# A change to a kernel

A Trainium2 kernel in raw Bass. Each change is traced through the code before it is run; then its result is given, and at the end why.

## The inputs

The reference program's inputs, by name, type and shape:

~~~text
x: float32 [1536, 512]
src: int32 [26112]
dst: int32 [26112]
edge_type_2: int32 [26112]
edge_weight: float32 [26112]
L0_gnn_img_feats: float32 [64, 36, 1024]
L0_gnn_Wf: float32 [512, 256]
L0_gnn_bf: float32 [256]
L0_gnn_Wi: float32 [1024, 256]
L0_gnn_bi: float32 [256]
L0_gnn_Wa: float32 [256, 1]
L0_gnn_ba: float32 [1]
L0_gnn_Wn: float32 [512, 512]
L0_gnn_bn: float32 [512]
L0_gnn_Wim: float32 [1024, 512]
L0_gnn_bim: float32 [512]
L0_gnn_Wap: float32 [1024, 512]
L0_gnn_bap: float32 [512]
L1_gnn_basis1: float32 [30, 512, 512]
L1_gnn_att1: float32 [2, 30]
L1_gnn_gate_w1: float32 [2, 512, 1]
L1_gnn_root1: float32 [512, 512]
L1_gnn_bias1: float32 [512]
L1_gnn_basis2: float32 [30, 512, 512]
L1_gnn_att2: float32 [2, 30]
L1_gnn_gate_w2: float32 [2, 512, 1]
L1_gnn_root2: float32 [512, 512]
L1_gnn_bias2: float32 [512]
L2_gnn_W1: float32 [512, 512]
L2_gnn_b1: float32 [512]
L2_gnn_Ws: float32 [4, 512, 512]
L2_gnn_bs: float32 [4, 512]
L2_gnn_eps: float32 [5]
L3_gnn_weight: float32 [512, 512]
L3_gnn_bias: float32 [512]
~~~

## The kernel

This version passes the check below. Parts that the changes do not touch are left out, as marked.

~~~python
import concourse.bass as bass
from concourse import mybir
from contextlib import ExitStack
F32, F16, BF16 = mybir.dt.float32, mybir.dt.float16, mybir.dt.bfloat16
I32 = mybir.dt.int32
ALU, ACT, AX = mybir.AluOpType, mybir.ActivationFunctionType, mybir.AxisListType
P = 128
N, D = 1536, 512
NT = N // P
E = 26112
ET = E // P
EC = ET + 4
ER = ET // 2
W = 16
NW = N // W
STEP = 3
SLOTS = 5
MOST = ET
TW = W * 2 * NT
AWW = W * NT
REL = 4
RING = 3
CHUNKS_OF = {1: 8, 2: 8, 3: 4, 4: 4, 5: 4, 6: 4, 7: 4, 8: 0}
V_OF = {1: 0, 3: 1, 4: 2, 5: 3, 6: 4, 7: 5}
NORM_OF = {0: 0, 2: 1, 7: 2, 8: 3}
R_OF = {n: r for r, n in NORM_OF.items()}
BB_COUNT = {3: 2, 4: 2, 5: 3, 6: 3, 7: 4, 8: 4}
MEASURED = (0, 2, 4, 5, 6, 7)
N_SMALL = 7 + 4
LO_BY = 4096.0
RG, PJ = 36, 256
FAR = 1000.0
def tick(r, i):
    return NT * r + i + 1
def program(nc, ins, out):
    with ExitStack() as ctx:
        def sb(name, shape, dt):
            return ctx.enter_context(nc.sbuf_tensor(name, shape, dt))
        def sem(name):
            return ctx.enter_context(nc.semaphore(name))
        adj = sb("adj", [P, 3, NT, N], F16)
        hs = sb("hs", [P, 2, 2, NT, D], F16)
        xt = sb("xt", [P, NT, 4, P], F32)
        ident = sb("ident", [P, P], F32)
        ident16 = sb("ident16", [P, P], F16)
        psum = ctx.enter_context(nc.psum_tensor("psum", [P, 8, 512], F32))
# ... lines 47 to 50 left out
        ones = sb("ones", [P, P], BF16)
        img_t = sb("img_t", [P, 8, RG], F32)
        one_pad = sb("one_pad", [P, 64], F32)
        wa = sb("wa", [P, 2], F32)
        bcols = sb("bcols", [P, 2, 4], F32)
        pbias = sb("pbias", [P, 2, RG], F32)
        bcol = sb("bcol", [P, 8], F32)
        norm2 = sb("norm2", [P, NT], F32)
        sm = sb("sm", [P, 2, NT], F32)
# ... lines 60 to 70 left out
        def part(buf, byte, shape, dt=F32):
            n = 1
            for d in shape:
                n *= d
            v = buf[:, byte // 2:(byte + n * 4) // 2].bitcast(dt)
            if len(shape) == 1:
                return v
            names = "abcd"[:len(shape)]
            return v.rearrange(f"p ({' '.join(names)}) -> p {' '.join(names)}", **{k: n_ for k, n_ in zip(names, shape)})
        H1 = 2 * NT * D * 2
        wt = part(hflat, 0, [4, D])
        wbm = part(hflat, 8192, [4, D])
        wi = part(hflat, 16384, [8, PJ])
        wn_t = part(hflat, 16384, [4, D])
        x_first = part(hflat, H1, [NT, D])
        proj = part(hflat, H1, [2, N])
        att_t = proj[:, 0, :]
        logit_t = proj[:, 1, :]
        g2 = part(hflat, H1 + 18432, [D])
        g_t = part(hflat, H1 + 20480, [4, RG])
        att = part(hflat, H1 + 22528, [NT, RG])
        first_st = part(hflat, H1 + 24256, [5, NT])
        moments = first_st[:, 0:2, :].rearrange("p a t -> p (a t)").rearrange("p (t a) -> p t a", a=2)
        img = ua[:, :, :].rearrange("p a n -> p (a n)")
        wf = wb[:, 0, :, 0:PJ]
        X_GROUPS = ((0, 4), (4, 7), (7, NT))
        X_ORDER = (9, 10, 11, 0, 1, 2, 3, 4, 5, 6, 7, 8)
        def x_group(i):
            return 0 if i < 4 else 1 if i < 7 else 2
        adj_flat = [adj[:, m, :, :].rearrange("p j n -> p (j n)") for m in range(3)]
        LOGIT = (2, 3, 7)
        LOTS = 3 * 9
        second = part(adj_flat[2], 0, [4, 512])
        halves_at = [[part(adj_flat[2], 8192, [4, 512])], [part(hflat, H1 + 12288, [3, 512]), part(adj_flat[2], 16384, [1, 512])]]
        def first_of(n, g):
            return halves_at[n % 2][0][:, g, :] if n % 2 == 0 or g < 3 else halves_at[1][1][:, 0, :]
        squares8 = adj_flat[2][:, 0:8 * D].bitcast(BF16).rearrange("p (c n) -> p c n", c=8)
        squares4 = img.bitcast(BF16).rearrange("p (c n) -> p c n", c=4)
        wim = part(adj_flat[2], 18432, [8, D])
        wb_top = part(adj_flat[2], 18432 + 4096, [4, D])
        bap = part(adj_flat[2], 34816, [D])
        TS_HALF = 18432 // 2
# ... lines 113 to 119 left out
        def squares_of(r):
            v = ua[:, :, :] if r - 1 in NORM_OF else kits[kit_of[r - 1]]["yb"]
            return v.bitcast(BF16)[:, :, 0:D]
        sup = part(hflat, 0, [NT, D])
        aw = part(adj[:, 1:3, :, :].rearrange("p m j n -> p (m j n)"), 0, [NT, N])
        xs_dram = [nc.dram_tensor(f"x{k}_scratch", [N, D], F32, kind="Internal").ap() for k in range(3)]
        as_dram = nc.dram_tensor("as_scratch", [P, NT * N], F16, kind="Internal").ap()
        ts_dram = nc.dram_tensor("ts_scratch", [P, NT * N], F16, kind="Internal").ap()
        wc_dram = [nc.dram_tensor(f"comb{k}_scratch", [8, P, D], F32, kind="Internal").ap() for k in range(2)]
        aw_dram = nc.dram_tensor("aw_scratch", [P, NT, N], F32, kind="Internal").ap()
        flat = hs[:, :, :, :, :].rearrange("p a b c d -> p (a b c d)")
        at = 0
        def lay(n, dt, shape_str=None, **kw):
            nonlocal at
            size = n * (2 if dt in (F16, BF16) else 4) // 2
            v = flat[:, at:at + size]
            at += size
            if dt != F16:
                v = v.bitcast(dt)
            return v.rearrange(shape_str, **kw) if shape_str else v
# ... lines 140 to 148 left out
        FAR_CHUNKS = 52
        def basis_of(n):
            return (n + 1) % 4 if n < FAR_CHUNKS else (n + 1) % 2
        def nth_of(n):
            return len([m for m in range(n + 1) if basis_of(m) == basis_of(n)])
        def follower(n):
            return min([m for m in range(n + 1, 64) if basis_of(m) == basis_of(n)], default=None)
# ... lines 156 to 174 left out
        LOOPED = SLOTS - 1
        def static_slots(w):
            return 2 * (w % 2), 2 * (w % 2) + 1
        spare = wb[:, :, :, :].rearrange("p a b n -> p (a b n)")[:, 2 * NT * P:2 * NT * P + 2 * D].rearrange("p (k n) -> p k n", k=2)
        mixed = [ua[:, 0, :], ua[:, 1, :], spare[:, 0, :], spare[:, 1, :]]
        typed = wb[:, :, :, :].rearrange("p a b n -> p (a b n)").bitcast(F16)[:, 0:2 * 2 * NT * P].rearrange("p (k m j d) -> p k m j d", k=2, m=2, j=NT)
        assert 2 * at <= H1 + 7 * 2048
        c_ready = sem("c_ready")
        edges_in = sem("edges_in")
# ... lines 184 to 198 left out
        dve_done = sem("dve_done")
        weights = {k: sem("in_" + k) for k in ("wf", "wi", "img", "wim", "small", "wn", "wt", "wbm", "bap", "ts_a", "ts_b", "ts_in", "root", "l1a", "l1b", "aw", "att", "as_out", "as_in")}
        gin_in = [sem(f"gin_in{k}") for k in range(6)]
        bias_in = {}
        x_in = [sem(f"x_in{k}") for k in range(NT // 3)]
        tiny = sem("tiny_ready")
        U_BANK = (2, 3, 6)
        x_ps, x_cp, x_sq = sem("x_ps"), sem("x_cp"), sem("x_sq")
        proj_ps, proj_cp = sem("proj_ps"), sem("proj_cp")
        imgt_ps, imgt_cp, ip_ps, pb_ready = sem("imgt_ps"), sem("imgt_cp"), sem("ip_ps"), sem("pbias_ready")
        ip_cp, ipt_ps, g_ps, g_cp = sem("ip_cp"), sem("ipt_ps"), sem("g_ps"), sem("g_cp")
        first_ready, second_ready, first_scaled, halves_ready, halves_used = [sem(x) for x in (
            "first_ready", "second_ready", "first_scaled", "halves_ready", "halves_used")]
# ... lines 212 to 238 left out
        FOLD_BANK = (4, 5, 6)
        U0_BANK = (4, 5, 6, 1)
        PROJ_BANK = (0, 4, 0)
        STD_GROUPS = ((0, 8), (8, 9), (9, 10), (10, 11), (11, 12))
        STD_AT = (0, 5, 7, 9, 11)
        NORMAL_AT = {8: (0,), 10: (1,), 11: (2, 3)}
        BACK_FIRST = {9: 2, 10: 5, 11: 8}
        BACK_LAST = {8: (0, 1), 9: (3, 4), 10: (6, 7), 11: (9,)}
        def std_tick(n, i):
            return len(STD_GROUPS) + tick(n - 1, i)
        def group_of(i):
            return [k for k, (a, b) in enumerate(STD_GROUPS) if a <= i < b][0]
        block = ctx.enter_context(nc.Block())
        BLOCKS = N // P
        PER = P // W
        CH = 2 * 32
# ... lines 255 to 269 left out
        def evicted(w):
            return win_free[w % RING], w // RING + 2
        def staged_again(s):
            return lot_of[("turn", s - 2, 5)] + 1
        def leaves(n):
            kind, a, q = side[n]
            return kind == "turn" or q % 2 == 1
        def bank_of(n):
            kind, a, q = side[n]
            if kind == "basis":
                return 7
            return 6 + q % 2 if a == BLOCKS - 1 else 6
        def side_copied(n):
            return len([m for m in range(n + 1) if leaves(m)])
        def last_in_bank(n):
            return max([m for m in range(n) if leaves(m) and bank_of(m) == bank_of(n)], default=None)
# ... lines 286 to 288 left out
        FIRST_BITS, STEPS_BITS = ET.bit_length(), MOST.bit_length()
        PACKED = ((NW * MOST) << (FIRST_BITS + STEPS_BITS)) + (ET << STEPS_BITS) + MOST
        def unpack(v):
            why = "packed from values within these bounds"
            return (nc.s_assert_within((v >> STEPS_BITS) & ((1 << FIRST_BITS) - 1), 0, ET - 1, skip_runtime_bounds_check_because=why),
                    nc.s_assert_within(v & ((1 << STEPS_BITS) - 1), 1, MOST, skip_runtime_bounds_check_because=why),
                    nc.s_assert_within(v >> (FIRST_BITS + STEPS_BITS), 0, NW * MOST, skip_runtime_bounds_check_because=why))
        @block.sync
        def _(sp):
# ... lines 298 to 300 left out
            def load_chunk(n):
                l, c = n // (CH // 2), n % (CH // 2)
                c = c // 2 + 16 * (c % 2)
                sp.dma_start(basis[basis_of(n)][0:120, :], bases[l][:, c * (4 * D):(c + 1) * (4 * D)]).then_inc(basis_in[basis_of(n)], 16)
# ... lines 305 to 310 left out
            small = [
                (bcol[:, 0:2], ins["L0_gnn_bf"].rearrange("(k p) -> p k", p=P)),
                (bcol[:, 2:4], ins["L0_gnn_bi"].rearrange("(k p) -> p k", p=P)),
                (bcol[:, 4:5], ins["L0_gnn_ba"].unsqueeze(0).broadcast_to([P, 1])),
                (wa[:, :], ins["L0_gnn_Wa"].rearrange("(k p) o -> p (k o)", p=P)),
                (epsc[:, 0:5], ins["L2_gnn_eps"].unsqueeze(0).broadcast_to([P, 5])),
                (bcols[:, 0, :], ins["L0_gnn_bn"].rearrange("(k p) -> p k", p=P)),
                (bcols[:, 1, :], ins["L0_gnn_bim"].rearrange("(k p) -> p k", p=P)),
            ]
            for l in range(2):
# ... lines 321 to 323 left out
            FIRST_SMALL = 8
            def x_load(g):
                a, b = X_GROUPS[g]
                sp.dma_start(x_first[:, a:b, :], ins["x"][P * a:P * b, :].rearrange("(k p) d -> p k d", p=P)).then_inc(x_in[g], 16)
            for n in range(CH):
# ... lines 329 to 332 left out
                if FIRST_SMALL <= n < FIRST_SMALL + N_SMALL:
                    to, of = small[n - FIRST_SMALL]
                    sp.dma_start(to, of, allow_slow_non_contiguous=True).then_inc(weights["small"], 16)
                if follower(n):
                    sp.wait_ge(side_ps, lot + 1)
# ... lines 338 to 347 left out
            def x_tile(src, i):
                return src[P * i:P * i + P, :]
# ... lines 350 to 354 left out
            for k in range(4):
                sp.wait_ge(comb_out[k], 64 * 9)
            sp.dma_start(img[0:RG, :], ins["L0_gnn_img_feats"][0]).then_inc(weights["img"], 16)
            sp.dma_start(wi, ins["L0_gnn_Wi"].rearrange("(k p) n -> p k n", p=P)).then_inc(weights["wi"], 16)
            sp.dma_start(wb[:, 1, :, :], ins["L0_gnn_Wn"].rearrange("(k p) n -> p k n", p=P)).then_inc(weights["wn"], 16)
            sp.wait_ge(side_out, side_copied(len(side) - 1))
# ... lines 361 to 364 left out
            sp.wait_ge(weights["ts_b"], 16)
            sp.dma_start(wim, ins["L0_gnn_Wim"].rearrange("(k p) n -> p k n", p=P)).then_inc(weights["wim"], 16)
            sp.dma_start(wbm, wap[1]).then_inc(weights["wbm"], 16)
            sp.dma_start(bap[0:RG, :], ins["L0_gnn_bap"].unsqueeze(0).broadcast_to([RG, D])).then_inc(weights["bap"], 16)
            def bias(slot, k, of):
                sp.dma_start(kits[k]["bb"][:, slot, :], of.unsqueeze(0).broadcast_to([P, D])).then_inc(bb_in[slot], 16)
            def norm_tiles(n, k, src, dst, early=None):
                for i in range(NT + 2):
                    if i == 2 and early:
                        early()
                    if i < NT:
                        if i >= 2:
                            sp.wait_ge(var_ready, tick(n, i - 2))
                        sp.dma_start(kits[k]["xin"][:, i % 2, :], x_tile(src, i)).then_inc(res_in[i % 2], 16)
                    if i >= 2:
                        sp.wait_ge(y_ready, tick(n, i - 2))
                        sp.dma_start(x_tile(dst, i - 2), kits[k]["yb"][:, i % 2, :]).then_inc(y_out[i % 2], 16)
            def relation(l, t):
                sp.dma_start(wb[:, t, :, :], wc_dram[l][4 * t:4 * t + 4].rearrange("j p o -> p j o")).then_inc(weights["l1" + "ab"[l]], 16)
            def roots(l):
                sp.dma_start(root, ins[f"L1_gnn_root{l + 1}"].rearrange("(k p) n -> p k n", p=P)).then_inc(weights["root"], 16)
            def first_load(i):
                if i >= 2:
                    sp.wait_ge(var_ready, i - 1)
                sp.dma_start(kits[0]["xin"][:, i % 2, :], x_tile(ins["x"], i)).then_inc(res_in[i % 2], 16)
            def first_store(i):
                sp.wait_ge(y_ready, tick(0, i))
                sp.dma_start(x_tile(xs_dram[0], i), kits[0]["yb"][:, i % 2, :]).then_inc(y_out[i % 2], 16)
            def gin_weights(l):
                r = 3 + l
                w_in = ins["L2_gnn_W1"] if l == 0 else ins["L2_gnn_Ws"][l - 1]
                sp.dma_start(wb[:, r % 2, :, :], w_in.rearrange("(k p) n -> p k n", p=P)).then_inc(gin_in[l], 16)
            def gin_bias(l):
                bias((3 + l) % 2, 2, ins["L2_gnn_b1"] if l == 0 else ins["L2_gnn_bs"][l - 1])
# ... lines 399 to 458 left out
        def _(pool):
            pool.memset(ident[:], 0.0).then_inc(c_ready, 1)
            pool.wait_ge(c_ready, 1)
            pool.affine_select(out=ident[:], in_=ident[:], compare_op=ALU.not_equal, fill=1.0, base=0,
                               pattern=[[-1, P]], channel_multiplier=1).then_inc(c_ready, 1)
            pool.wait_ge(c_ready, 2)
            pool.tensor_copy(pick[0:30, 0:120].rearrange("p (b j) -> p b j", j=4), ident[0:30, 0:30].unsqueeze(2).broadcast_to([30, 30, 4])).then_inc(picked, 1)
            pool.iota(win16, [[W, NW]], base=0, channel_multiplier=0,
                      allow_small_or_imprecise_dtypes=True).then_inc(c_ready, 1)
            pool.iota(tileno[:, 0:2], [[1, 2]], base=1, channel_multiplier=2,
                      allow_small_or_imprecise_dtypes=True).then_inc(c_ready, 1)
            pool.iota(tileno[:, 2:4], [[-1, 2]], base=int(FAR), channel_multiplier=-2,
                      allow_small_or_imprecise_dtypes=True).then_inc(c_ready, 1)
            pool.memset(attw[:], 0.0).then_inc(c_ready, 1)
            pool.iota(iota_s, [[1, REL * TW]], base=0, channel_multiplier=0,
                      allow_small_or_imprecise_dtypes=True).then_inc(c_ready, 1)
            pool.tensor_copy(ident16[:], ident[:])
            pool.memset(ones[:], 1.0)
            pool.memset(gw[:], 0.0)
            pool.memset(one_pad[:, 0:31], 0.0)
            pool.memset(one_pad[:, 31:32], 1.0)
            pool.memset(one_pad[:, 32:64], 0.0)
            pool.memset(bcol[:, 5:6], 1e-5).then_inc(c_ready, 1)
            for k in range(SLOTS):
                pool.sem_inc(onehot_free[k], 1)
# ... lines 484 to 503 left out
        def _(dve):
            n_dve = [0]
            def step(ins_):
                n_dve[0] += 1
                ins_.then_inc(dve_done, 1)
                dve.wait_ge(dve_done, n_dve[0])
# ... lines 510 to 554 left out
            step(dve.tensor_copy(attc[0:120, :, :], psum[0:120, 5, 0:4].rearrange("p (l t) -> p l t", l=2)))
            step(dve.tensor_reduce(attm[0:120, :], ident[0:120, 0:120].rearrange("p (b j) -> p j b", j=4), AX.X, ALU.add))
            for l in range(2):
                for t in range(2):
# ... lines 559 to 572 left out
            def window(w):
                return dve.value_load(wrow_i[0:1, 0, w:w + 1], min_val=0, max_val=PACKED)
            def sum_types(s):
                for k in range(RING):
                    dve.wait_ge(*evicted(PER * s + PER - 1 - k))
                dve.tensor_tensor(adj[:, 0, :, P * s:P * s + P], typed[:, s % 2, 0, :, :], typed[:, s % 2, 1, :, :], ALU.add).then_inc(typed_summed, 1)
            dve.wait_ge(c_ready, 7)
            def onehots(k, t, n, u):
                dve.tensor_scalar(onehot_s[k], iota_s[:, 0:P], ecol[:, 0, bass.ds(t, 1)], None, ALU.is_equal)
                dve.tensor_scalar(onehot_t[k], iota_s[:, TW * u:TW * u + TW], krel[:, n % 2, 0, bass.ds(t, 1)], None, ALU.is_equal)
                dve.tensor_scalar(onehot_w[k], iota_s[:, AWW * u:AWW * u + AWW], krel[:, n % 2, 1, bass.ds(t, 1)],
                                  ecol[:, 3, bass.ds(t, 1)], ALU.is_equal, ALU.mult).then_inc(onehot_ready[k], 1)
            why = "a window's tiles end less than a step past its last tile"
            first, steps, before = unpack(window(0))
            for w in range(NW):
                n, u = w // REL, w % REL
                if u == 0:
                    dve.wait_ge(krel_ready, n + 1)
                one, two = static_slots(w)
                dve.wait_ge(onehot_free[one], w // 2 + 1)
                onehots(one, first, n, u)
                if w + 1 < NW:
                    following = window(w + 1)
                dve.wait_ge(onehot_free[two], w // 2 + 1)
                onehots(two, nc.s_assert_within(first + 1, 0, EC - 1, skip_runtime_bounds_check_because=why), n, u)
                with dve.Fori(0, steps) as q:
                    dve.wait_ge(onehot_free[LOOPED], before + q + 1)
                    onehots(LOOPED, nc.s_assert_within(first + q + 2, 0, EC - 1, skip_runtime_bounds_check_because=why), n, u)
                if w + 1 < NW:
                    first, steps, before = unpack(following)
                if w >= PER and w % PER == RING:
                    sum_types(w // PER - 1)
            sum_types(BLOCKS - 1)
            for n, i in enumerate(X_ORDER):
                if i == 6:
                    dve.wait_ge(row_out, 16 * (NT + 1))
                dve.wait_ge(x_ps, n + 1)
                dve.tensor_copy(xt[:, i, :, :].rearrange("p k n -> p (k n)"), psum[:, 4 + n % 4, :]).then_inc(x_cp, 1)
            def projected(c):
                for h in range(2):
                    dve.wait_ge(proj_ps, 2 * c + h + 1)
                    dve.tensor_copy(proj[:, h, 512 * c:512 * c + 512], psum[:, PROJ_BANK[c] + h, :]).then_inc(proj_cp, 1)
            def wn_turned(ks):
                for q in ks:
                    dve.wait_ge(wnt_ps, q + 1)
                    dve.tensor_copy(wn_t[:, q, :], psum[:, 6 + q % 2, :]).then_inc(wnt_cp, 1)
            dve.wait_ge(imgt_ps, 1)
            dve.tensor_copy(img_t[:, :, :].rearrange("p k r -> p (k r)"), psum[:, 2, 0:8 * RG]).then_inc(imgt_cp, 1)
            dve.wait_ge(x_sq, NT)
            projected(0)
            dve.wait_ge(ip_ps, 1)
            dve.tensor_copy(g2[0:RG, 0:PJ], psum[0:RG, 3, 0:PJ]).then_inc(ip_cp, 1)
            wn_turned((0, 1))
            dve.wait_ge(weights["small"], 16 * N_SMALL)
            dve.wait_ge(ipt_ps, 1)
            for h in range(2):
                x = dve.tensor_scalar(pbias[:, h, :], psum[:, 3, PJ + RG * h:PJ + RG * h + RG], bcol[:, 2 + h:3 + h], bcol[:, h:h + 1], ALU.add, ALU.add)
            x.then_inc(pb_ready, 1)
            projected(1)
            wn_turned((2, 3))
            projected(2)
            seen = [0]
            def column_max(bank, n_slots):
                seen[0] += 4 * n_slots
                dve.wait_ge(sq_used, seen[0])
                dve.tensor_reduce(scl[:, 3:4], psum[:, bank:bank + n_slots, :].rearrange("p b c -> p (b c)"), AX.X, ALU.max).then_inc(col_read, 1)
            def next_column_max(i, r):
                if i == 10 and r < 8:
                    column_max(2, 2 if r in (1, 2) else 1)
            def scale(bound2=None, bias_ap=None):
                if bound2 is None:
                    dve.tensor_reduce(scl[:, 4:5], norm2[:], AX.X, ALU.max).then_inc(r2_col, 1)
                dve.wait_ge(col_read, n_scale[0] + 1)
                if bound2 is None:
                    n_r2[0] += 1
                    dve.wait_ge(r2_all, n_r2[0])
                    step(dve.tensor_scalar(scl[:, 6:7], scl[:, 3:4], scl[:, 5:6], 4.0, ALU.mult, ALU.mult))
                else:
                    step(dve.tensor_scalar(scl[:, 6:7], scl[:, 3:4], float(bound2), None, ALU.mult))
                if bias_ap is not None:
                    step(dve.tensor_reduce(scl[:, 7:8], bias_ap, AX.X, ALU.max, apply_absolute_value=True))
                    step(dve.tensor_scalar(scl[:, 7:8], scl[:, 7:8], scl[:, 7:8], 4.0, ALU.mult, ALU.mult))
                    step(dve.tensor_tensor(scl[:, 6:7], scl[:, 6:7], scl[:, 7:8], ALU.add))
                step(dve.tensor_scalar(scl[:, 6:7], scl[:, 6:7], 1e-30, 1e38, ALU.max, ALU.min))
                step(dve.tensor_scalar(scl_i[:, 0:1], scl[:, 6:7].bitcast(I32), 23, None, ALU.logical_shift_right))
                step(dve.tensor_scalar(scl_i[:, 0:1], scl_i[:, 0:1], 1.0, None, ALU.add))
                step(dve.tensor_scalar(scl_i[:, 0:1], scl_i[:, 0:1], 1, None, ALU.logical_shift_right))
                step(dve.tensor_scalar(scl_i[:, 1:2], scl_i[:, 0:1], 49.0, None, ALU.add))
                step(dve.tensor_scalar(scl_i[:, 0:1], scl_i[:, 0:1], -1.0, 205.0, ALU.mult, ALU.add))
                dve.tensor_scalar(scl[:, 0:2].bitcast(I32), scl_i[:, 0:2], 23, None, ALU.logical_shift_left).then_inc(scale_ready, 1)
                n_scale[0] += 1
                dve.wait_ge(scale_ready, n_scale[0])
            n_r2, n_scale = [0], [0]
            def norm_end(n, i, k, st, y):
                kit = kits[k]
                dve.wait_ge(std_ready, std_tick(n, i))
                step(dve.reciprocal(st[:, 9:10], st[:, 8:9]))
                if tick(n, i) > 2:
                    t = NT * n + i
                    dve.wait_ge(y_out[i % 2], 16 * (t // 2))
                if n < 3 and i >= 2:
                    dve.wait_ge(t_ps, tick(R_OF[n], i - 2))
                dve.tensor_scalar(kit["yb"][:, i % 2, :], y, st[:, 6:7], st[:, 9:10], ALU.subtract, ALU.mult).then_inc(y_ready, 1)
                dve.wait_ge(y_ready, tick(n, i))
            kit = kits[0]
            n_halves = [0]
            def softmax_turn(c):
                dve.wait_ge(halves_used, 9 * c + 9)
                dve.tensor_scalar(logit_t[:, 512 * c:512 * c + 512], psum[:, LOGIT[c], :], bcol[:, 4:5], None, ALU.add).then_inc(lt_ready, 1)
            def softmax_shift(c):
                dve.wait_ge(ln_ps, c + 1)
                logits = psum[:, LOGIT[c], :].rearrange("p (i g c) -> p i g c", i=4, g=4)[:, :, :, 0:9]
                step(dve.tensor_reduce(sm[:, 0, 4 * c:4 * c + 4], logits, AX.XY, ALU.max))
                for g in range(4):
                    x = dve.tensor_tensor(att[:, 4 * c:4 * c + 4, 9 * g:9 * g + 9], logits[:, :, g, :], sm[:, 0, 4 * c:4 * c + 4].unsqueeze(2).broadcast_to([P, 4, 9]), ALU.subtract)
                x.then_inc(logit_ready, 1)
            def softmax_end(c):
                mine = att[:, 4 * c:4 * c + 4, :]
                dve.wait_ge(exp_ready, c + 1)
                step(dve.tensor_reduce(sm[:, 1, 4 * c:4 * c + 4], mine, AX.X, ALU.add))
                step(dve.reciprocal(sm[:, 1, 4 * c:4 * c + 4], sm[:, 1, 4 * c:4 * c + 4]))
                dve.tensor_tensor(mine, mine, sm[:, 1, 4 * c:4 * c + 4].unsqueeze(2).broadcast_to([P, 4, RG]), ALU.mult).then_inc(att_ready, 1)
            def softmax_back(c):
                dve.wait_ge(att_ps, c + 1)
                dve.tensor_copy(att_t[0:RG, 512 * c:512 * c + 512], psum[0:RG, LOGIT[c], :]).then_inc(att_cp, 1)
            def halves():
                n = n_halves[0]
                if n == LOTS:
                    return
                n_halves[0] += 1
                dve.wait_ge(first_ready, n + 1)
                for v in halves_at[n % 2]:
                    x = dve.tensor_scalar(v, v, wa[:, 0:1], None, ALU.mult)
                x.then_inc(first_scaled, 1)
                dve.wait_ge(first_scaled, n + 1)
                dve.wait_ge(second_ready, n + 1)
                g = 0
                for v in halves_at[n % 2]:
                    groups = v.shape[1]
                    x = dve.scalar_tensor_tensor(v, second[:, g:g + groups, :], wa[:, 1:2], v, ALU.mult, ALU.add)
                    g += groups
                x.then_inc(halves_ready, 1)
                if n == 9:
                    softmax_turn(0)
                if n == 10:
                    softmax_shift(0)
                if n == 11:
                    softmax_end(0)
            def folded(f):
                dve.wait_ge(fold_ps, f + 1)
                to = wb[:, 0, f, :] if f < 4 else wb_top[:, f - 4, :]
                x = dve.tensor_copy(to, psum[:, FOLD_BANK[f % 3], :])
                x.then_inc(fold_cp, 1)
                if f < 4:
                    dve.wait_ge(fold_cp, f + 1)
                    dve.tensor_tensor(squares4[:, f, :], to, to, ALU.mult).then_inc(sq_ready, 1)
            halves()
            folded(0)
            folded(1)
            halves()
            folded(2)
            halves()
            folded(3)
            dve.wait_ge(ct_ps, 1)
            dve.tensor_copy(vt[:, :], psum[:, 1, :]).then_inc(ct_ready, 1)
            halves()
            dve.wait_ge(g_ps, 1)
            dve.tensor_copy(g2[0:RG, :], psum[0:RG, 3, :]).then_inc(g_cp, 1)
            folded(4)
            dve.wait_ge(gt_ps, 1)
            for q in range(4):
                x = dve.tensor_scalar(g_t[:, q, :], psum[:, 3, RG * q:RG * q + RG], bcols[:, 1, q:q + 1], None, ALU.add)
            x.then_inc(gt_ready, 1)
            halves()
            folded(5)
            column_max(0, 1)
            dve.wait_ge(ct_ready, 1)
            scale(None, vt[:, :])
            folded(6)
            halves()
            dve.wait_ge(weights["bap"], 16)
            dve.wait_ge(g2_ps, 1)
            dve.tensor_tensor(g2[0:RG, :], psum[0:RG, 1, :], bap[0:RG, :], ALU.add).then_inc(g2_ready, 1)
            folded(7)
            for i in range(NT):
                if i % 2 == 0:
                    halves()
                dve.wait_ge(u_ps, i + 1)
                if i >= 2:
                    dve.wait_ge(u_lo, i - 1)
                dve.tensor_tensor(ua[:, i % 2, :], psum[:, U0_BANK[i % 4], :], vt[:, :], ALU.add).then_inc(shifted, 1)
                dve.wait_ge(shifted, i + 1)
                dve.tensor_scalar(hs[:, 0, 0, i, :], ua[:, i % 2, :], scl[:, 0:1], None, ALU.mult).then_inc(u_hi, 1)
                dve.wait_ge(u_hi, i + 1)
                dve.scalar_tensor_tensor(hs[:, 0, 1, i, :], ua[:, i % 2, :], scl[:, 0:1], hs[:, 0, 0, i, :], ALU.mult, ALU.subtract).then_inc(u_lo, 1)
            softmax_back(0)
            def normal(k):
                a, b = STD_GROUPS[k]
                dve.wait_ge(std_ready, k + 1)
                step(dve.reciprocal(first_st[:, 3, a:b], first_st[:, 2, a:b]))
                dve.scalar_tensor_tensor(first_st[:, 4, a:b], moments[:, a:b, 0], -1.0, first_st[:, 3, a:b], ALU.mult, ALU.mult).then_inc(norm_ready, 1)
            for i in range(NT):
                halves()
                if i == 3:
                    softmax_turn(1)
                dve.wait_ge(acc_ps, i + 1)
                dve.tensor_scalar(ua[:, i % 2, :], psum[:, i % 2, :], scl[:, 1:2], None, ALU.mult).then_inc(acc_read, 1)
                if i == 3:
                    softmax_shift(1)
                if i in (4, 8):
                    softmax_back(i // 4)
                if i == 7:
                    softmax_turn(2)
                halves()
                for k in NORMAL_AT.get(i, ()):
                    normal(k)
                row = xt[:, i, :, :].rearrange("p k n -> p (k n)")
                dve.wait_ge(acc_read, i + 1)
                dve.wait_ge(o_ps, i + 1)
                dve.tensor_tensor(row, psum[:, 4 + i % 2, :], ua[:, i % 2, :], ALU.add).then_inc(o_read, 1)
                dve.wait_ge(o_read, i + 1)
# ... lines 794 to 806 left out
            def layernorm(n, i, k, y):
                st = lnst[:, i % 2, :]
                step(dve.bn_stats(st[:, 0:6], y))
                dve.bn_aggr(st[:, 6:8], st[:, 0:6]).then_inc(var_ready, 1)
                norm_end(n, i, k, st, y)
# ... lines 812 to 848 left out
            def own(i):
                return xt[:, i, :, :].rearrange("p k n -> p (k n)")
            def log_softmax_end(i):
                v, st = kit["yb"][:, i % 2, :], lnst[:, i % 2, :]
                dve.wait_ge(lsm_exp, i + 1)
                step(dve.tensor_tensor(sml[:, i % 2, 3:4], sml[:, i % 2, 0:1], sml[:, i % 2, 2:3], ALU.subtract))
                dve.wait_ge(res_in[i % 2], 16 * ((2 * NT + i) // 2 + 1))
                dve.wait_ge(y_out[i % 2], 16 * ((2 * NT + i) // 2))
                if i >= 2:
                    dve.wait_ge(t_ps, tick(7, i - 2))
                step(dve.scalar_tensor_tensor(v, ua[:, i % 2, :], sml[:, i % 2, 3:4], kit["xin"][:, i % 2, :], ALU.add, ALU.add))
                step(dve.bn_stats(st[:, 0:6], v))
                dve.bn_aggr(st[:, 6:8], st[:, 0:6]).then_inc(var_ready, 1)
            def normed(i):
                v, st = kit["yb"][:, i % 2, :], lnst[:, i % 2, :]
                dve.wait_ge(std_ready, std_tick(2, i))
                step(dve.tensor_scalar(st[:, 10:11], st[:, 7:8], 1e-5, st[:, 9:10], ALU.add, ALU.mult))
                step(dve.tensor_scalar(st[:, 10:11], st[:, 10:11], st[:, 9:10], -0.5, ALU.mult, ALU.mult))
                step(dve.tensor_scalar(st[:, 9:10], st[:, 10:11], 1.5, st[:, 9:10], ALU.add, ALU.mult))
                dve.tensor_scalar(v, v, st[:, 6:7], st[:, 9:10], ALU.subtract, ALU.mult).then_inc(y_ready, 1)
            for l in range(5):
# ... lines 870 to 880 left out
                for i in range(NT):
# ... lines 882 to 888 left out
                    if l == 4:
                        step(dve.tensor_scalar(ua[:, i % 2, :], ua[:, i % 2, :], 0.0, None, ALU.max))
                        dve.tensor_reduce(sml[:, i % 2, 0:1], ua[:, i % 2, :], AX.X, ALU.max, negate=True).then_inc(lsm_neg, 1)
                        if i >= 2:
                            normed(i - 2)
# ... lines 894 to 912 left out
        def _(act):
            for l in range(2):
                act.dma_start(attv[0:30, l, :], ins[f"L1_gnn_att{l + 1}"].rearrange("t b -> b t"), allow_slow_non_contiguous=True).then_inc(weights["att"], 16)
            act.wait_ge(ranges_ready, 1)
            def side_lot(n, kind, a, q):
# ... lines 918 to 940 left out
            def move_keys(n):
                act.wait_ge(krel_ready, n)
                for a, by in ((0, REL * TW), (1, REL * AWW)):
                    x = act.activation(krel[:, n % 2, a, :], krel[:, (n - 1) % 2, a, :], ACT.Copy, bias=float(-by))
                x.then_inc(krel_ready, 1)
# ... lines 946 to 964 left out
            def step(ins_):
                n_act[0] += 1
                ins_.then_inc(act_done, 1)
                act.wait_ge(act_done, n_act[0])
# ... lines 969 to 974 left out
            def colnorms(slot, chunks, squares):
                for c in chunks:
                    seen[0] += 1
                    if seen[0] > 2:
                        act.wait_ge(sq_used, seen[0] - 2)
                    act.activation(squares[:, c % 2, :], wb[:, slot + c // 4, c % 4, :], ACT.Square).then_inc(sq_ready, 1)
            def softmax_exp(c):
                act.wait_ge(logit_ready, c + 1)
                act.activation(att[:, 4 * c:4 * c + 4, :], att[:, 4 * c:4 * c + 4, :], ACT.Exp).then_inc(exp_ready, 1)
            def next_colnorms(r, i):
                c = 2 * (i - 5)
                if 0 <= c < CHUNKS_OF[r]:
                    if c == 0:
                        act.wait_ge(weights["l1" + "ab"[r - 1]] if r < 3 else gin_in[r - 3], 32 if r < 3 else 16)
                    colnorms(0 if r < 3 else r % 2, (c, c + 1), squares_of(r))
            act.wait_ge(pb_ready, 1)
            act.wait_ge(weights["ts_a"], 16)
            for n in range(LOTS):
# ... lines 993 to 997 left out
                for g in range(4):
                    x = act.activation(first_of(n, g), proj[:, 0, 512 * c:512 * c + 512], ACT.Tanh, bias=pbias[:, 0, 9 * g + a:9 * g + a + 1])
                x.then_inc(first_ready, 1)
                if n == 11:
# ... lines 1002 to 1004 left out
                for g in range(4):
                    x = act.activation(second[:, g, :], proj[:, 1, 512 * c:512 * c + 512], ACT.Tanh, bias=pbias[:, 1, 9 * g + a:9 * g + a + 1])
                x.then_inc(second_ready, 1)
                if n == 19:
# ... lines 1009 to 1014 left out
            def first_std(k):
                a, b = STD_GROUPS[k]
                act.wait_ge(var_ready, b)
                act.activation(first_st[:, 2, a:b], moments[:, a:b, 1], ACT.Sqrt, bias=bcol[:, 5:6]).then_inc(std_ready, 1)
            for i in range(NT + 1):
                if i < NT:
# ... lines 1021 to 1033 left out
            def transposed(r, i):
                act.wait_ge(t_ps, tick(r, i))
                act.activation(xt[:, i, :, :].rearrange("p k n -> p (k n)"), psum[:, 7, :], ACT.Copy).then_inc(t_cp, 1)
                next_colnorms(r + 1, i)
            def std(n, i):
                act.wait_ge(var_ready, tick(n, i))
                act.activation(lnst[:, i % 2, 8:9], lnst[:, i % 2, 7:8], ACT.Sqrt, bias=bcol[:, 5:6]).then_inc(std_ready, 1)
            def rstd(i):
                st = lnst[:, i % 2, :]
                act.wait_ge(var_ready, tick(2, i))
                step(act.activation(st[:, 8:9], st[:, 7:8], ACT.Ln, bias=bcol[:, 5:6]))
                act.activation(st[:, 9:10], st[:, 8:9], ACT.Exp, scale=-0.5).then_inc(std_ready, 1)
            def relu(r, i):
                act.wait_ge(acc_read, tick(r, i))
                act.activation(ua[:, i % 2, :], ua[:, i % 2, :], ACT.Relu).then_inc(relu_ready, 1)
                act.wait_ge(relu_ready, tick(V_OF[r], i))
                act.activation(kits[kit_of[r]]["mt"][:, i % 2, :, :].rearrange("p k n -> p (k n)"), ua[:, i % 2, :], ACT.Square,
                               accum_out=norm2[:, i:i + 1]).then_inc(v_ready, 1)
            def u_hi_tile(r, i):
                if r < 8 and i == 0:
                    act.wait_ge(scale_ready, 1 + r)
                act.wait_ge(u_ps, tick(r, i))
                if r < 8:
                    act.activation(hs[:, 0, 0, i, :], psum[:, U_BANK[i % 3], :], ACT.Copy, scale=scl[:, 0:1]).then_inc(u_hi, 1)
                else:
                    act.activation(sup[:, i, :], psum[:, U_BANK[i % 3], :], ACT.Copy).then_inc(u_hi, 1)
            SOON = 2
# ... lines 1061 to 1123 left out
        def _(pe):
# ... lines 1125 to 1127 left out
            for a in range(4):
                for h in range(2):
                    c = 256 * (a % 2) + ER * h
                    x = pe.transpose(psum[:, a // 2, c:c + ER], erow[0:ER, a, P * h:P * h + P], ident[0:ER, 0:ER])
            x.then_inc(ecol_ps, 1)
            pe.wait_ge(span_ready, 4)
            for f in range(2):
                for h in range(2):
                    x = pe.transpose(psum[0:NW, 2 + f, ER * h:ER * h + ER], span[0:ER, f, h, :], ident[0:ER, 0:ER])
            x.then_inc(spant_ps, 1)
            pe.wait_ge(picked, 1)
            pe.wait_ge(weights["att"], 32)
            pe.matmul(psum[0:120, 5, 0:4], pick[0:30, 0:120], attv[0:30, :, :].rearrange("p l t -> p (l t)"), start=True, stop=True).then_inc(att_all, 1)
            pe.wait_ge(wcol_ready, 1)
            for f in range(2):
                x = pe.matmul(psum[0:1, 4, NW * f:NW * f + NW], wcol[0:NW, 2 + f:3 + f], ident[0:NW, 0:NW], start=True, stop=True)
            x.then_inc(wrow_ps, 1)
            pe.wait_ge(ranges_ready, 1)
            pe.wait_ge(attw_ready, 2)
            pe.wait_ge(c_ready, 8)
            def side_lot(n, kind, a, q):
# ... lines 1149 to 1151 left out
                if kind == "basis":
                    c, h = a * (CH // 2) + q, q % 2
                    pe.wait_ge(basis_in[basis_of(c)], 16 * nth_of(c))
                    for v in range(4):
                        x = pe.matmul(bank[32 * v:32 * v + 32, :], attw[0:120, a, 1 - h:33 - h], basis[basis_of(c)][0:120, D * v:D * v + D], start=h == 0, stop=h == 1, skip_group_check=True)
                else:
                    if q == 0:
# ... lines 1159 to 1164 left out
                    else:
                        for m in range(4):
                            x = pe.transpose(bank[:, P * m:P * m + P], aw_stage[:, a % 2, 4 * (q - 3) + m, :], ident[:])
                x.then_inc(side_ps, 1)
            def window(w):
                return pe.value_load(wrow_i[0:1, 0, w:w + 1], min_val=0, max_val=PACKED)
            def counts(b, k, first):
                pe.matmul(win[b][:, 0, 0:TW], onehot_s16[k], onehot_t[k], start=first, stop=True, skip_group_check=True)
                pe.matmul(win[b][:, 1, 0:AWW], onehot_s[k], onehot_w[k], start=first, stop=True, skip_group_check=True).then_inc(onehot_free[k], 1)
            for w in range(NW):
                b = w % RING
                pe.wait_ge(win_free[b], w // RING + 1)
                one, two = static_slots(w)
                pe.wait_ge(onehot_ready[one], w // 2 + 1)
                counts(b, one, True)
                pe.wait_ge(onehot_ready[two], w // 2 + 1)
                counts(b, two, False)
                _, steps, before = unpack(window(w))
                with pe.Fori(0, steps) as q:
                    pe.wait_ge(onehot_ready[LOOPED], before + q + 1)
                    counts(b, LOOPED, False)
                for lot in by_window[w]:
                    side_lot(*lot)
            pe.wait_ge(side_out, side_copied(len(side) - 1))
            for n, i in enumerate(X_ORDER):
                pe.wait_ge(x_in[x_group(i)], 16)
                if n >= 4:
                    pe.wait_ge(x_cp, n - 3)
                for k in range(4):
                    x = pe.transpose(psum[:, 4 + n % 4, P * k:P * k + P], x_first[:, i, P * k:P * k + P], ident[:])
                x.then_inc(x_ps, 1)
            pe.wait_ge(weights["img"], 16)
            for k in range(8):
                x = pe.transpose(psum[:, 2, RG * k:RG * k + RG], img[0:RG, P * k:P * k + P], ident[0:RG, 0:RG])
            x.then_inc(imgt_ps, 1)
            def projected(c):
                pe.wait_ge(x_cp, NT if c else 7)
                if c == 2:
                    pe.wait_ge(proj_cp, 2)
                for h in range(2):
                    for k in range(4):
                        x = pe.matmul(psum[:, PROJ_BANK[c] + h, :].rearrange("p (a n) -> p a n", a=4), wf[:, k, P * h:P * h + P], xt[:, 4 * c:4 * c + 4, k, :], start=k == 0, stop=k == 3)
                    x.then_inc(proj_ps, 1)
            def wn_turned(ks):
                for q in ks:
                    if q >= 2:
                        pe.wait_ge(wnt_cp, q - 1)
                    for k in range(4):
                        x = pe.transpose(psum[:, 6 + q % 2, P * k:P * k + P], wb[:, 1, k, P * q:P * q + P], ident[:])
                    x.then_inc(wnt_ps, 1)
            pe.wait_ge(weights["wf"], 16)
            projected(0)
            pe.wait_ge(imgt_cp, 1)
            pe.wait_ge(weights["wi"], 16)
            for k in range(8):
                x = pe.matmul(psum[0:RG, 3, 0:PJ], img_t[:, k, :], wi[:, k, :], start=k == 0, stop=k == 7)
            x.then_inc(ip_ps, 1)
            pe.wait_ge(weights["wn"], 16)
            pe.wait_ge(x_cp, NT)
            wn_turned((0, 1))
            pe.wait_ge(ip_cp, 1)
            for h in range(2):
                x = pe.transpose(psum[:, 3, PJ + RG * h:PJ + RG * h + RG], g2[0:RG, P * h:P * h + P], ident[0:RG, 0:RG])
            x.then_inc(ipt_ps, 1)
            projected(1)
            wn_turned((2, 3))
            projected(2)
            seen = [0]
            def colnorms(bank, chunks, squares):
                for c in chunks:
                    seen[0] += 1
                    pe.wait_ge(sq_ready, seen[0])
                    pe.matmul(psum[:, bank + c // 4, :], ones[:], squares[:, c % squares.shape[1], :], start=c % 4 == 0, stop=c % 4 == 3).then_inc(sq_used, 1)
            def rows(bank, i, w, first=True, last=True):
                for k in range(4):
                    x = pe.matmul(psum[:, bank, :], xt[:, i, k, :], w[:, k, :], start=first and k == 0, stop=last and k == 3)
                return x
            def aggregate(r, i, mats, between=None):
                n = 0
                for t, m in enumerate(mats):
                    for j in range(NT):
                        if i == 0 and t == 0:
                            pe.wait_ge(u_hi, tick(r, j))
                            pe.wait_ge(u_lo, tick(r, j))
                        for half in range(2):
                            n += 1
                            own = r in range(3, 8)
                            x = pe.matmul(psum[:, i % 2 + (4 * half if own else 0), :], adj[:, m, j, P * i:P * i + P], hs[:, t, half, j, :],
                                          start=n == 1 or (own and n == 2), stop=n == 2 * NT * len(mats) or (own and n == 2 * NT - 1))
                        if n == 2 * NT * len(mats):
                            x.then_inc(acc_ps, 1)
                        if between:
                            between(j)
            def back(i):
                for k in range(4):
                    x = pe.transpose(psum[:, 7, P * k:P * k + P], src_t(i)[:, P * k:P * k + P], ident[:])
                return x
            def next_colnorms(r, i):
                c = 2 * (i - 6)
                if 0 <= c < CHUNKS_OF[r]:
                    colnorms(2, (c, c + 1), squares_of(r))
            def all_gates(l):
                pe.wait_ge(t_cp, tick(l, NT - 1))
                for k in range(4):
                    for c in range(3):
                        x = pe.matmul(psum[32 * c:32 * c + 32, 6, :], gw[:, l, k, :], xt[:, 4 * c:4 * c + 4, k, :], start=k == 0, stop=k == 3)
                x.then_inc(gate_ps, 1)
                pe.wait_ge(gate_cp, l + 1)
                for q in range(4):
                    x = pe.transpose(psum[:, 7, 96 * q:96 * q + 96], vt[0:96, P * q:P * q + P], ident[0:96, 0:96])
                x.then_inc(gate_t, 1)
            def u_tile(r, i):
# ... lines 1277 to 1297 left out
            def softmax_turn(c):
                pe.wait_ge(lt_ready, c + 1)
                for k in range(4):
                    x = pe.transpose(psum[:, LOGIT[c], P * k:P * k + P], logit_t[:, 512 * c + P * k:512 * c + P * k + P], ident[:])
                x.then_inc(ln_ps, 1)
            def softmax_back(c):
                pe.wait_ge(att_ready, c + 1)
                for k in range(4):
                    x = pe.transpose(psum[0:RG, LOGIT[c], P * k:P * k + P], att[:, 4 * c + k, :], ident[:])
                x.then_inc(att_ps, 1)
            def dots():
                n = n_dots[0]
                if n == LOTS:
                    return
                n_dots[0] += 1
                c, a = divmod(n, 9)
                if n == 9:
                    pe.wait_ge(pb_ready, 1)
                pe.wait_ge(halves_ready, n + 1)
                for g in range(4):
                    x = pe.matmul(psum[32 * g:32 * g + 32, LOGIT[c], :], one_pad[:, 31 - a:63 - a], first_of(n, g), start=a == 0, stop=a == 8)
                x.then_inc(halves_used, 1)
                if n == 9:
                    softmax_turn(0)
                if n == 18:
                    softmax_turn(1)
            def folded(f):
                if f >= 3:
                    pe.wait_ge(fold_cp, f - 2)
                w = wt if f < 4 else wbm
                for k in range(4):
                    x = pe.matmul(psum[:, FOLD_BANK[f % 3], :], wn_t[:, k, P * (f % 4):P * (f % 4) + P], w[:, k, :], start=k == 0, stop=k == 3)
                x.then_inc(fold_ps, 1)
            pe.wait_ge(wnt_cp, 4)
            pe.wait_ge(proj_cp, 4)
            pe.wait_ge(weights["wt"], 16)
            folded(0)
            folded(1)
            dots()
            folded(2)
            folded(3)
            dots()
            pe.wait_ge(proj_cp, 6)
            pe.wait_ge(weights["small"], 16 * N_SMALL)
            for k in range(4):
                x = pe.matmul(psum[:, 1, :], bcols[:, 0, k:k + 1].broadcast_to([P, P]), wt[:, k, :], start=k == 0, stop=k == 3)
            x.then_inc(ct_ps, 1)
            colnorms(0, range(4), squares4)
            dots()
            pe.wait_ge(weights["wim"], 16)
            pe.wait_ge(pb_ready, 1)
            for c in range(8):
                x = pe.matmul(psum[0:RG, 3, :], img_t[:, c, :], wim[:, c, :], start=c == 0, stop=c == 7)
            x.then_inc(g_ps, 1)
            pe.wait_ge(weights["wbm"], 16)
            folded(4)
            dots()
            pe.wait_ge(g_cp, 1)
            for k in range(4):
                x = pe.transpose(psum[:, 3, RG * k:RG * k + RG], g2[0:RG, P * k:P * k + P], ident[0:RG, 0:RG])
            x.then_inc(gt_ps, 1)
            folded(5)
            folded(6)
            dots()
            pe.wait_ge(gt_ready, 1)
            pe.wait_ge(ct_ready, 1)
            for k in range(4):
                pe.matmul(psum[0:RG, 1, :], g_t[:, k, :], wt[:, k, :], start=k == 0, stop=False)
            for k in range(4):
                x = pe.matmul(psum[0:RG, 1, :], bcols[:, 0, k:k + 1].broadcast_to([P, RG]), wbm[:, k, :], start=False, stop=k == 3)
            x.then_inc(g2_ps, 1)
            folded(7)
            dots()
            for i in range(NT):
                if i < 2:
                    pe.wait_ge(fold_cp, 7 + i)
                if i == 3:
                    pe.wait_ge(g2_ready, 1)
                if i >= 4:
                    pe.wait_ge(u_lo, i - 3)
                rows(U0_BANK[i % 4], i, wb[:, 0, :, :]).then_inc(u_ps, 1)
                if i % 2 == 1:
                    dots()
            softmax_back(0)
            def turned_back(j):
                pe.wait_ge(y_ready, tick(0, j))
                if j >= 2:
                    pe.wait_ge(t_cp, tick(0, j - 2))
                for k in range(4):
                    x = pe.transpose(psum[:, 6 + j % 2, P * k:P * k + P], kits[0]["yb"][:, j % 2, P * k:P * k + P], ident[:])
                x.then_inc(t_ps, 1)
            for i in range(NT):
                if i >= 2:
                    pe.wait_ge(acc_read, tick(0, i - 2))
                aggregate(0, i, [0])
                dots()
                if i in (4, 8):
                    softmax_back(i // 4)
                if i in BACK_FIRST:
                    turned_back(BACK_FIRST[i])
                if i == 9:
                    colnorms(2, range(8), squares8)
                if i >= 2:
                    pe.wait_ge(o_read, tick(0, i - 2))
                rows(4 + i % 2, i, wb_top, last=False)
                pe.wait_ge(att_cp, i // 4 + 1)
                pe.matmul(psum[:, 4 + i % 2, :], att_t[0:RG, P * i:P * i + P], g2[0:RG, :], start=False, stop=True).then_inc(o_ps, 1)
                if i == 7:
                    softmax_turn(2)
# ... lines 1407 to 1412 left out
            def finish(r, i, src, ready):
# ... lines 1414 to 1423 left out
                for k in range(4):
                    x = pe.transpose(psum[:, 7, P * k:P * k + P], src[:, i % 2, P * k:P * k + P], ident[:])
                x.then_inc(t_ps, 1)
                next_colnorms(r + 1, i)
# ... lines 1428 to 1470 left out
def kernel(**inputs):
# ... lines 1472 to 1476 left out
    for name, a in inputs.items():
        a = np.ascontiguousarray(a)
        arrays[f"in_{name}"] = a
        aps[name] = nc.dram_tensor(f"in_{name}", a.shape, mybir.dt.from_np(a.dtype), kind="ExternalInput").ap()
    out = nc.dram_tensor("out", [N, D], F32, kind="ExternalOutput").ap()
# ... lines 1482 to 1485 left out
~~~

## The check

Each version is built for the chip and then run in the instruction-level simulator with its race detector on. The run must end, and the outputs must be finite and agree with the reference within bounds. A version can fail by a data race, a semaphore race, a deadlock, NaN or inf, wrong values, a read of memory that it has not written, or a refusal by the build. The simulator fills memory that was never written with NaN and refuses most reads of bytes that still belong to an earlier tile.

## Change 1, to the kernel above

~~~diff
--- before.py
+++ after.py
@@ -621,12 +621,14 @@
             dve.wait_ge(x_sq, NT)
             projected(0)
             dve.wait_ge(ip_ps, 1)
-            dve.tensor_copy(g2[0:RG, 0:PJ], psum[0:RG, 3, 0:PJ]).then_inc(ip_cp, 1)
+            for h in range(2):
+                x = dve.tensor_copy(g2[64 * h:64 * h + RG, 0:P], psum[64 * h:64 * h + RG, 3, 0:P])
+            x.then_inc(ip_cp, 1)
             wn_turned((0, 1))
             dve.wait_ge(weights["small"], 16 * N_SMALL)
             dve.wait_ge(ipt_ps, 1)
             for h in range(2):
-                x = dve.tensor_scalar(pbias[:, h, :], psum[:, 3, PJ + RG * h:PJ + RG * h + RG], bcol[:, 2 + h:3 + h], bcol[:, h:h + 1], ALU.add, ALU.add)
+                x = dve.tensor_scalar(pbias[:, h, :], psum[:, 3 - h, PJ:PJ + RG], bcol[:, 2 + h:3 + h], bcol[:, h:h + 1], ALU.add, ALU.add)
             x.then_inc(pb_ready, 1)
             projected(1)
             wn_turned((2, 3))
@@ -737,11 +739,13 @@
             dve.tensor_copy(vt[:, :], psum[:, 1, :]).then_inc(ct_ready, 1)
             halves()
             dve.wait_ge(g_ps, 1)
-            dve.tensor_copy(g2[0:RG, :], psum[0:RG, 3, :]).then_inc(g_cp, 1)
+            for h in range(2):
+                x = dve.tensor_copy(g2[64 * h:64 * h + RG, 0:PJ], psum[64 * h:64 * h + RG, 3, 0:PJ])
+            x.then_inc(g_cp, 1)
             folded(4)
             dve.wait_ge(gt_ps, 1)
             for q in range(4):
-                x = dve.tensor_scalar(g_t[:, q, :], psum[:, 3, RG * q:RG * q + RG], bcols[:, 1, q:q + 1], None, ALU.add)
+                x = dve.tensor_scalar(g_t[:, q, :], psum[:, 7 if q >= 2 else 3, RG * q:RG * q + RG], bcols[:, 1, q:q + 1], None, ALU.add)
             x.then_inc(gt_ready, 1)
             halves()
             folded(5)
@@ -1217,14 +1221,15 @@
             pe.wait_ge(imgt_cp, 1)
             pe.wait_ge(weights["wi"], 16)
             for k in range(8):
-                x = pe.matmul(psum[0:RG, 3, 0:PJ], img_t[:, k, :], wi[:, k, :], start=k == 0, stop=k == 7)
+                for h in range(2):
+                    x = pe.matmul(psum[64 * h:64 * h + RG, 3, 0:P], img_t[:, k, :], wi[:, k, P * h:P * h + P], start=k == 0, stop=k == 7, skip_group_check=True)
             x.then_inc(ip_ps, 1)
             pe.wait_ge(weights["wn"], 16)
             pe.wait_ge(x_cp, NT)
             wn_turned((0, 1))
             pe.wait_ge(ip_cp, 1)
             for h in range(2):
-                x = pe.transpose(psum[:, 3, PJ + RG * h:PJ + RG * h + RG], g2[0:RG, P * h:P * h + P], ident[0:RG, 0:RG])
+                x = pe.transpose(psum[:, 3 - h, PJ:PJ + RG], g2[64 * h:64 * h + RG, 0:P], ident[64 * h:64 * h + RG, 64 * h:64 * h + RG])
             x.then_inc(ipt_ps, 1)
             projected(1)
             wn_turned((2, 3))
@@ -1347,14 +1352,16 @@
             pe.wait_ge(weights["wim"], 16)
             pe.wait_ge(pb_ready, 1)
             for c in range(8):
-                x = pe.matmul(psum[0:RG, 3, :], img_t[:, c, :], wim[:, c, :], start=c == 0, stop=c == 7)
+                for h in range(2):
+                    x = pe.matmul(psum[64 * h:64 * h + RG, 3, 0:PJ], img_t[:, c, :], wim[:, c, PJ * h:PJ * h + PJ], start=c == 0, stop=c == 7, skip_group_check=True)
             x.then_inc(g_ps, 1)
             pe.wait_ge(weights["wbm"], 16)
             folded(4)
             dots()
             pe.wait_ge(g_cp, 1)
             for k in range(4):
-                x = pe.transpose(psum[:, 3, RG * k:RG * k + RG], g2[0:RG, P * k:P * k + P], ident[0:RG, 0:RG])
+                at = 64 * (k // 2)
+                x = pe.transpose(psum[:, 7 if at else 3, RG * k:RG * k + RG], g2[at:at + RG, P * (k % 2):P * (k % 2) + P], ident[at:at + RG, at:at + RG])
             x.then_inc(gt_ps, 1)
             folded(5)
             folded(6)
~~~

### Trace

1. Hunks in order.
 - DVE, image projection: the one copy of `psum[0:RG, 3, 0:PJ]` becomes two, at partitions 0:36 and 64:100, columns 0:128, into `g2`; `ip_cp` is incremented by the second. The `pbias` read moves to `psum[:, 3 - h, PJ:PJ + RG]`.
 - DVE, `g`: two copies of 256 columns at partitions 0:36 and 64:100; `g_cp` on the second. `g_t` reads bank 7 for q >= 2, else bank 3.
 - PE, image projection: sixteen matmuls into bank 3 at partitions 0:36 and 64:100. The two transposes go to banks 3 and 2, columns 256:292.
 - PE, `g`: sixteen matmuls of 256 columns into bank 3 on the same partitions. The four transposes go to banks 3, 3, 7, 7, with a local name `at`.

2. Values of the first projection. For h=0 the moving operand is `wi[:, k, 0:128]`, for h=1 `wi[:, k, 128:256]`; `wi` has shape [128, 8, 256], so both slices are inside it. Row 64+r of bank 3, column c, holds projection column 128+c. DVE copies it to `g2[64 + r, c]`, and the transpose of h=1 writes it to `psum[c, 2, 256 + r]`. `pbias[:, 1, :]` reads bank 3-1=2, columns 256:292. The old code had column 128+c at `psum[c, 3, 256 + 36 + r]`, read for h=1. The values are the same, and the bias columns are unchanged.

3. Values of the second. `wim[:, c, 256*h:256*h+256]` lies within D=512. `g2[64*h + r, j]` holds g column 256h+j. The transposes: k=0 takes rows 0:36, columns 0:128; k=1 columns 128:256; k=2 rows 64:100, columns 0:128, which is g column 256 on; k=3 columns 128:256, which is 384 on. So k covers g columns 128k, as before. Destinations are columns 36k, so 0 and 36 in bank 3, and 72 and 108 in bank 7. The `g_t` reads for q=0,1 take bank 3 at 0 and 36, and for q=2,3 bank 7 at 72 and 108. All four agree.

4. Do the two interleaved accumulation groups in bank 3 destroy each other? Both use `start=k == 0`. The Trainium skill's PSUM page states that such a matmul clears bits over the bank times the quadrants it writes. M=36 from partition 0 covers quadrants 0 and 1; from partition 64 it covers quadrants 2 and 3. The sets are disjoint, so h=1's first matmul leaves h=0's bits alone. Partitions 36:64 and 100:128 get bits but no data, and neither copy reads them. `skip_group_check=True` is given on both, as in the basis matmuls.

5. May the two column tiles write one bank at once? The same page quotes that different column tiles may access one bank on disjoint partitions, while different row tiles may not. The matmuls contract over 128 partitions with `img_t` and `wi`, so there is one row tile. No conflict follows.

6. Transposes are the other case. The h=0 transpose reads partitions 0:36 and the h=1 transpose 64:100, so they lie in different row tiles. Would they hit one bank together? They write banks 3 and 2. In the second set k=0,1 (rows from 0) write bank 3 and k=2,3 (rows from 64) write bank 7. No bank receives two row tiles in either set.

7. Is bank 2 free at the h=1 transpose? Its last contents are the transposed image, `psum[:, 2, RG * k:...]`, read by the DVE copy that increments `imgt_cp`; PE ran `pe.wait_ge(imgt_cp, 1)` before the projection. `projected` uses banks 0,1 and 4,5, and `wn_turned` banks 6 and 7. The body behind `x_sq` is partly left out, but DVE waits `x_sq` at NT before `ip_cp`, and PE waits `ip_cp`, so that work is finished too.
 The next writer of bank 2 is `dots()` with n=0, LOGIT[0]=2. It waits `halves_ready` 1, which needs `first_ready`, and ACT waits `pb_ready` before that loop. `pb_ready` is on the last `pbias` read, of bank 2 itself. Ordered.

8. Is bank 7 free at the k=2,3 transposes? Its previous writer is `wn_turned` q=3 (6+1), read under `wnt_cp`; `pe.wait_ge(wnt_cp, 4)` stands before `folded(0)`. `folded` uses banks 4,5,6. The next writer is `dots()` with n=18 (LOGIT[2]=7). Lots 0 to 5 are issued around the folds, 6 to 11 in the rows loop, and 12 on in the aggregate loop. PE has by then passed `pe.wait_ge(gt_ready, 1)`, whose increment sits on the q=3 read. Ordered. Lot 18 starts with `a == 0`, which clears the bits left by the transposes.

9. Bank 3: the transpose for h=0 writes columns 256:292 after `ip_cp`; the g matmuls follow `pe.wait_ge(pb_ready, 1)`, and the k=0,1 transposes follow `g_cp`. LOGIT[1]=3 starts at n=9, after `gt_ready`. While DVE reads banks 3 and 7 for `g_t`, PE runs at most `folded(5)` and `folded(6)` in banks 6 and 4, so no reader meets a writer.

10. Do the new rows 64:100 of `g2` touch live bytes? `g2` is H1+18432 to H1+20480. `x_first` is 12 tiles of 2048 bytes, so `g2` overlays tile 9. Its transpose is the first in X_ORDER, DVE has waited for every `x_ps` up to 12, and the `x_sq` wait precedes the copy. `proj` ends at H1+12288 and the odd halves end at H1+18432. `g_t` starts at H1+20480. No overlap with a live buffer. The later write `g2[0:RG, :]` waits `g2_ps`, behind the transposes on PE.

11. Increments: each is kept on the last instruction of its loop, once, so the waits of 1 still match. The skill's TensorE page says MATMULs complete in program order, and the ScalarE/VectorE queues are strict FIFO. The second DVE copy therefore stands for both, the form already used by the `pbias` and `g_t` loops.

12. Operands. Starts at 0 and 64 match the tile positions named by the TensorE page (0/32/64/96). `ident[64:100, 64:100]` is an identity block, its partitions equal those of `g2[64:100]`, and its source is full after `c_ready`. Each copy keeps its partitions, one PSUM input, fp32 output to SBUF. Column tiles with fp32 operands are already used in `dots`. A row tile of 36 rows from partition 64 is new in the printed lines; the Trainium skill does not forbid it for fp32 transposes, and the page describes row tiling by start partition. This stays the one unproved point.

13. Name `at`: it becomes local to the PE function. Would an earlier line there read the outer `at`? The printed PE lines do not; its users are `lay` and the assertion outside. Parts of `finish` and `u_tile` are left out and are not guessed at.

14. Weighing: values, banks, bits and orders all close. The riskiest new access is the row-tile-64 transposes into banks 2 and 7, closed by `pe.wait_ge(imgt_cp, 1)` and `pe.wait_ge(wnt_cp, 4)` on the write side, and by `pb_ready` and `gt_ready` on the read side. The forecast is that the version passes, with a small remaining chance of a refusal over the tile shape.

Verdict before the run: it passes the check (chance of passing: 87 in 100).

### Result

The version passed the check. It also gave the right result on a Trainium2 chip.

## Why change 1 passed

A near version failed with a data race:

~~~text
PsumBankConflict: PSUM bank conflict (core 0): PE WRITE(psum) and the earlier PE WRITE(psum) both use PSUM bank 3, partitions 0-31, and nothing orders them: the earlier instruction is PE instruction #1388 and engine PE is only synchronized with PE instructions through #1379. PSUM collision: two Tensor Engine matmuls from different row tiles (stationary operands at SBUF partitions 0 and 64, tiling mode 64x128) write the same PSUM bank quadrant (partitions 0-127 and 0-127) without ordering. The PE array runs different row tiles of one tiling mode concurrently; on trn2 this is NRT error 1004 (PSUM_COLLISION) at 4 or more fp32 columns per matmul and silently wrong sums at 1-2 columns.
[cut]
~~~

From that version to this one:

~~~diff
--- before.py
+++ after.py
@@ -629,5 +629,5 @@
             dve.wait_ge(ipt_ps, 1)
             for h in range(2):
-                x = dve.tensor_scalar(pbias[:, h, :], psum[:, 3, PJ + RG * h:PJ + RG * h + RG], bcol[:, 2 + h:3 + h], bcol[:, h:h + 1], ALU.add, ALU.add)
+                x = dve.tensor_scalar(pbias[:, h, :], psum[:, 3 - h, PJ:PJ + RG], bcol[:, 2 + h:3 + h], bcol[:, h:h + 1], ALU.add, ALU.add)
             x.then_inc(pb_ready, 1)
             projected(1)
@@ -746,5 +746,5 @@
             dve.wait_ge(gt_ps, 1)
             for q in range(4):
-                x = dve.tensor_scalar(g_t[:, q, :], psum[:, 3, RG * q:RG * q + RG], bcols[:, 1, q:q + 1], None, ALU.add)
+                x = dve.tensor_scalar(g_t[:, q, :], psum[:, 7 if q >= 2 else 3, RG * q:RG * q + RG], bcols[:, 1, q:q + 1], None, ALU.add)
             x.then_inc(gt_ready, 1)
             halves()
@@ -1230,5 +1230,5 @@
             pe.wait_ge(ip_cp, 1)
             for h in range(2):
-                x = pe.transpose(psum[:, 3, PJ + RG * h:PJ + RG * h + RG], g2[64 * h:64 * h + RG, 0:P], ident[64 * h:64 * h + RG, 64 * h:64 * h + RG])
+                x = pe.transpose(psum[:, 3 - h, PJ:PJ + RG], g2[64 * h:64 * h + RG, 0:P], ident[64 * h:64 * h + RG, 64 * h:64 * h + RG])
             x.then_inc(ipt_ps, 1)
             projected(1)
@@ -1362,5 +1362,5 @@
             for k in range(4):
                 at = 64 * (k // 2)
-                x = pe.transpose(psum[:, 3, RG * k:RG * k + RG], g2[at:at + RG, P * (k % 2):P * (k % 2) + P], ident[at:at + RG, at:at + RG])
+                x = pe.transpose(psum[:, 7 if at else 3, RG * k:RG * k + RG], g2[at:at + RG, P * (k % 2):P * (k % 2) + P], ident[at:at + RG, at:at + RG])
             x.then_inc(gt_ps, 1)
             folded(5)
~~~

The place most likely to break is the pair of row tiles in the transposes. `g2[0:RG, ...]` and `g2[64:64 + RG, ...]` start at SBUF partitions 0 and 64, and nothing orders one transpose against the next on PE. The rule comes from the message, and the Trainium skill's PSUM page agrees: different row tiles of one tiling mode run concurrently and must not write one PSUM bank quadrant at the same time.

Two lines keep this right. `psum[:, 3 - h, PJ:PJ + RG]` sends the two tiles to banks 3 and 2. `psum[:, 7 if at else 3, RG * k:RG * k + RG]` sends them to banks 3 and 7. The DVE reads of `pbias` and `g_t` follow with the same bank choice.

The near version wrote both tiles to bank 3 at separate columns. Its message reports that bank, stationary operands at partitions 0 and 64, and mode 64x128. The message does not say which transpose pair; it is likely the `h` pair, which is issued first.

The new matmuls into bank 3 differ: they are column tiles at partitions 0 and 64 with a 128-partition contraction, so they write separate quadrants. Bank 2 is free when the `h` transposes are issued through `pe.wait_ge(imgt_cp, 1)`, and bank 7 when the four `g` transposes are issued through `pe.wait_ge(wnt_cp, 4)`. Their next users wait behind `pb_ready` and `gt_ready`.

The trace in hindsight. The forecast was right. Step 6 decided it: it asked whether the tiles at partitions 0 and 64 share a bank, and found banks 3 and 2, then 3 and 7. That is the fault the near version's message reports. Steps 4 and 5 separate this from the legal column tiles in bank 3, and steps 7 to 9 close the reuse of banks 2, 7 and 3. 

The pass, on the chip too, settles the doubt left in step 12 about a 36-row fp32 transpose from partition 64. It also settles step 13, which could not see `finish` and `u_tile`. Step 7 leaned partly on the left-out work behind `x_sq`.

To carry over. When a TensorE operation is split so that its operands start at SBUF partitions 0 and 64, check that unordered transposes of one tiling mode from the two row tiles write different PSUM banks or quadrants; different columns of one bank quadrant are not enough. Then check that each newly used bank is free before and read before its next writer.
